# Test-time-training linear layer gated by a top-two expert mixture

A Trainium2 kernel in raw Bass, and a series of changes to it. Each change is traced through the code, then its result is given.

The kernel processes 256 tokens per batch in eight groups of 32, each split into two minibatches of 16, and updates an inner weight W after each minibatch but the last. VectorE runs the chain of minibatch steps, ScalarE supplies square roots and expert activations, GPSIMD multiplies gate by up and masks keys, and TensorE fills eight PSUM banks with projections, key-query tiles and expert matmuls. SLOTS spreads 32 expert slots over groups 1 to 7, so expert work fills the gaps of the serial W chain. KP, QP, A and several staging buffers have two halves that alternate by group. Named semaphores with running counts order the engines, including an engine's own reads of what it has just written.

## The inputs

The reference program's inputs, by name, type and shape:

~~~text
L0_attn_hidden_states: float32 [4, 256, 256]
L0_attn_position_ids: int32 [4, 256]
L0_attn_q_w: float32 [256, 256]
L0_attn_k_w: float32 [256, 256]
L0_attn_v_w: float32 [256, 256]
L0_attn_o_w: float32 [256, 256]
L0_attn_W1: float32 [32, 8, 8]
L0_attn_b1: float32 [32, 1, 8]
L0_attn_ttt_norm_weight: float32 [32, 8]
L0_attn_ttt_norm_bias: float32 [32, 8]
L0_attn_ttt_lr_weight: float32 [32, 1, 256]
L0_attn_ttt_lr_bias: float32 [32, 1]
L0_attn_learnable_token_idx: float32 [16]
L0_attn_post_norm_weight: float32 [256]
L0_attn_post_norm_bias: float32 [256]
L0_ffn_router_gate: float32 [8, 256]
L0_ffn_expert_gate_up: float32 [8, 256, 256]
L0_ffn_expert_down: float32 [8, 128, 256]
~~~

## The kernel

This version passes the check below. Parts that the changes do not touch are left out, as marked.

~~~python
import concourse.bass as bass
from concourse import mybir
from contextlib import ExitStack
F32 = mybir.dt.float32
U32 = mybir.dt.uint32
ALU = mybir.AluOpType
ACT = mybir.ActivationFunctionType
AX = mybir.AxisListType
P = 128
B, L, HS = 4, 256, 256
NH, HD, K = 32, 8, 16
NG = 8
GT = L // NG
KC = HS // P
HH = P // HD
C1 = HD + 1
NE, NI = 8, 128
NF = 2 * B
NS = NF * NE // 2
SLOTS = [0, 4, 5, 5, 5, 4, 5, 4]
SMALL_WIDTHS = dict(gam=HD, bet=HD, w0=C1 * HD, lrb=1, gam_row=HS, bet_row=HS, lti=K, inv=K, iota=NE, hmask=4,
                    cmask=4, mask_tok=GT, mask_last=GT, post_w=KC, post_b=KC, ident=P, sel=P)
SMALL, SMALL_N = {}, 0
for name, width in SMALL_WIDTHS.items():
    SMALL[name] = (SMALL_N, width)
    SMALL_N += width
EPS, EPS_IN = 1e-6, 1e-5
BR = P + 1
def build(nc, x_bt_d, x_tok_d, small_d, wkv_d, wq_d, wlr_d, wrt_d, gup_d, down_d, wo_d, out_d):
    wblk_d = nc.dram_tensor("w_blocks", [B * KC * BR, P], F32, kind="Internal")
    grad_d = nc.dram_tensor("grad_rows", [P, HS], F32, kind="Internal")
    with ExitStack() as ctx:
        def sb(name, shape, dt=F32):
            return ctx.enter_context(nc.sbuf_tensor(name, shape, dt))
        def sem(name):
            return ctx.enter_context(nc.semaphore(name))
        bank = [ctx.enter_context(nc.psum_tensor(f"bank{i}", [P, 512], F32)) for i in range(8)]
        x_bt = sb("x_bt", [P, NG, HS])
        small = sb("small", [P, SMALL_N])
        wkv = sb("wkv", [P, 2, KC, HS])
        wq = sb("wq", [P, KC, HS])
        wo = sb("wo", [P, KC, HS])
        wlr = sb("wlr", [P, KC, NH])
        wrt = sb("wrt", [P, KC, NE])
        gup = sb("gup", [P, KC, NE, 2 * NI])
        down = sb("down", [P, NE, HS])
        x_tok = sb("x_tok", [P, NF, HS])
        wk, wv = wkv[:, 0], wkv[:, 1]
        def part(name):
            a, n = SMALL[name]
            return small[:, a:a + n]
        ident, hmask, cmask, mask_tok, mask_last, iota, inv, lti = (
            part(k) for k in ("ident", "hmask", "cmask", "mask_tok", "mask_last", "iota", "inv", "lti"))
        sel = small[0:4, SMALL["sel"][0]:SMALL["sel"][0] + P]
        gam_row, bet_row = part("gam_row"), part("bet_row")
        gam, bet, w0, lrb = part("gam"), part("bet"), part("w0"), part("lrb")
        post_w, post_b = part("post_w"), part("post_b")
        xn = sb("xn", [P, NG, HS])
        xnT = sb("xnT", [P, KC, NG, P])
        xnL = sb("xnL", [P, KC, B, L])
        ones_row = sb("ones_row", [1, P])
        eps_in = sb("eps_in", [P, 1])
        eps = sb("eps", [P, 1])
        stats = sb("stats", [P, NG, 6])
        mv = sb("mv", [P, NG, 2])
        std_in = sb("std_in", [P, NG])
        rstd_in = sb("rstd_in", [P, NG])
        wt = sb("wt", [P, KC, HS])
        wtree = sb("wtree", [P, KC * HS // 2])
        grow = sb("grow", [P, HS])
        growtree = sb("growtree", [P, HS // 2])
        tok = sb("tok", [P, K])
        ntok = sb("ntok", [P, 1])
        mask = sb("mask", [P, GT])
        mask2 = sb("mask2", [P, GT])
        g2 = sb("g2", [P, HD])
        xkT = sb("xkT", [P, KC, NG, P])
        xqT = sb("xqT", [P, KC, B, L])
        xkm = sb("xkm", [P, 2, KC, B, 4, GT])
        KP = sb("KP", [P, 2, C1, GT])
        QP = sb("QP", [P, 2, HD, GT])
        eta = sb("eta", [P, NG * GT])
        sig = sb("sig", [P, NG * GT])
        W = sb("W", [P, 2, C1 * HD])
# ... lines 85 to 87 left out
        T = sb("T", [P, 5, HD * K])
        S = sb("S", [P, 3, K])
# ... lines 90 to 101 left out
        A = sb("A", [P, 2, 4, KC * B * GT])
        wblk = sb("wblk", [P, 2, B * KC, P])
        biasr = sb("biasr", [4, B * HS])
        mx = sb("mx", [P, NF, 8])
        mi = sb("mi", [P, NF, 8], U32)
        mif = sb("mif", [P, NF, 2])
        gap = sb("gap", [P, NF])
        s12 = sb("s12", [P, 2, NF])
        oh = sb("oh", [P, 2, NF, NE])
        wexp = sb("wexp", [P, NF, NE])
        gate = sb("gate", [P, 2, 2, NI])
        upw = sb("upw", [P, 2, 2, NI])
        hh = sb("hh", [P, 2, 2, NI])
        hT = sb("hT", [P, 2, 2, P])
        G = sb("G", [P, NF, HS])
# ... lines 117 to 131 left out
        names = """x_a x_b small wkv wq wlr wrt gup down wo xt
            dve0 pool0 var std xn xnT xnTc kch kchc qch qchc eta etaT sig wt
            pair0 pair0T rows rowsc xqb route gap s12 wx rdve
            zero_w zero_d keys tile tile_done chain vrc rstd sg w w_saved w_loaded b_saved
            sgT sg_out sg_in sgp z0 z zh zc gu gact h hTp hT y g
            zg zv zs post0 ov os yn yTp yT o oc res fin out"""
        S_ = {n: sem("s_" + n) for n in names.split()}
        ROWS = slice(0, P)
        block = ctx.enter_context(nc.Block())
        def f_bank(f):
            return 4 + f % 2
        hmask8 = hmask.unsqueeze(1).unsqueeze(3).broadcast_to([P, B * NH // 4, 4, HD])
        @block.sync
        def _(sp):
# ... lines 146 to 155 left out
            def save_w(j):
                sp.wait_ge(S_["w"], 2 * j + 1)
                if j:
                    sp.wait_ge(S_["w_loaded"], 16 * j)
                sp.dma_start(bass.AP(wblk_d, 0, [[HD * P + HD, P], [P, HD], [1, HD]]),
                             W[:, 0, 0:HD * HD].rearrange("p (c d) -> p c d", d=HD)).then_inc(S_["w_saved"], 16)
            def load_w(j):
                sp.wait_ge(S_["w_saved"], 16 * (j + 1))
                if j >= 2:
                    sp.wait_ge(S_["z0"], j - 1)
                sp.dma_start(wblk[:, j % 2, :, :],
                             bass.AP(wblk_d, 0, [[P, P], [BR * P, B * KC], [1, P]])).then_inc(S_["w_loaded"], 16)
            def save_b(j):
                if j:
                    sp.wait_ge(S_["b_saved"], 16 * j)
                if j == 4:
                    sp.wait_ge(S_["zh"], 2)
                sp.dma_start(biasr[j % 4:j % 4 + 1, :].rearrange("p (q d) -> p q d", d=HD),
                             W[:, 0, HD * HD:]).then_inc(S_["b_saved"], 16)
            def save_grads(j):
                sp.wait_ge(S_["sgT"], j + 1)
                if j:
                    sp.wait_ge(S_["sg_in"], 64 * j)
                sp.dma_start(bass.AP(grad_d, 0, [[HS, P], [1, HS]]), sgT[:, :]).then_inc(S_["sg_out"], 16)
            def load_grads(j):
                sp.wait_ge(S_["sg_out"], 16 * (j + 1))
                if j >= 2:
                    sp.wait_ge(S_["sgp"], j - 1)
                for h in range(4):
                    sp.dma_start(sg4[GT * h:GT * h + GT, j % 2, :, :, :].rearrange("p b q d -> p b (q d)"),
                                 bass.AP(grad_d, NH // 4 * HD * h, [[HS, GT], [GT * HS, B], [1, NH // 4 * HD]])
                                 ).then_inc(S_["sg_in"], 16)
# ... lines 188 to 190 left out
            for j in range(NG):
# ... lines 192 to 199 left out
                if j == 3:
                    sp.dma_start(x_tok[:, :, :], x_tok_d).then_inc(S_["xt"], 16)
            for f in range(0, NF, 2):
                sp.wait_ge(S_["fin"], f + 2)
                sp.dma_start(out_d[:, f:f + 2, :], G[:, f:f + 2, :]).then_inc(S_["out"], 16)
            sp.wait_ge(S_["out"], 16 * NF // 2)
        @block.gpsimd
        def _(pool):
# ... lines 208 to 210 left out
            def link(ins):
                n[0] += 1
                ins.then_inc(S_["pool0"], 1)
                pool.wait_ge(S_["pool0"], n[0])
            def centre(full, tree, m):
                v = full.rearrange("p (m d) -> p m d", d=HD)
                t4 = tree.rearrange("p (m d) -> p m d", d=4)
                link(pool.tensor_tensor(t4, v[:, :, 0:4], v[:, :, 4:8], ALU.add))
                link(pool.tensor_tensor(t4[:, :, 0:2], t4[:, :, 0:2], t4[:, :, 2:4], ALU.add))
                link(pool.tensor_tensor(t4[:, :, 0:1], t4[:, :, 0:1], t4[:, :, 1:2], ALU.add))
                link(pool.tensor_scalar(t4[:, :, 0:1], t4[:, :, 0:1], -1.0 / HD, 0.0, ALU.mult, ALU.add))
                return pool.tensor_tensor(v, v, t4[:, :, 0:1].broadcast_to([P, m, HD]), ALU.add)
# ... lines 223 to 230 left out
            def masked_keys(j):
                pool.wait_ge(S_["kchc"], 2 + 2 * (j // 4))
                if j >= 2:
                    pool.wait_ge(S_["tile"], 5 * (j - 1))
                for h in range(4):
                    pool.tensor_scalar(xkm[:, j % 2, :, :, h, :],
                                       xkT[:, :, j, :].rearrange("p k (b t) -> p k b t", b=B),
                                       cmask[:, h:h + 1], 0.0, ALU.mult, ALU.add).then_inc(S_["keys"], 1)
            def hidden_product(i):
                pool.wait_ge(S_["gact"], 3 * (i + 1))
                if i >= 2:
                    pool.wait_ge(S_["hTp"], i - 1)
                pool.tensor_tensor(hh[:, i % 2, :, :], gate[:, i % 2, :, :], upw[:, i % 2, :, :],
                                   ALU.mult).then_inc(S_["h"], 1)
            def half_scale(u):
                for k in range(2):
                    pool.wait_ge(S_["zc"], 4 * u + 2 * k + 2)
                    pool.tensor_tensor(zg[:, k, :].rearrange("p (b c) -> p b c", c=HS),
                                       zc[:, u, 512 * k:512 * k + 512].rearrange("p (b c) -> p b c", c=HS),
                                       gam_row.unsqueeze(1).broadcast_to([P, 2, HS]), ALU.mult).then_inc(S_["zg"], 1)
            def pad_grads(j):
                pool.wait_ge(S_["sg_in"], 64 * (j + 1))
                if j >= 2:
                    pool.wait_ge(S_["z"], j - 1)
                pool.tensor_tensor(sgpad[:, j % 2, :, :, :, :].rearrange("p b q h d -> p (b q) h d"),
                                   sg4[:, j % 2, :, :, :].rearrange("p b q d -> p (b q) d").unsqueeze(2)
                                   .broadcast_to([P, B * NH // 4, 4, HD]),
                                   hmask8, ALU.mult).then_inc(S_["sgp"], 1)
            def first_half_gate():
                for f in range(4):
                    pool.wait_ge(S_["oc"], f + 1)
                    pool.tensor_tensor(G[:, f, :], zg[:, f // 2, HS * (f % 2):HS * (f % 2) + HS], G[:, f, :],
                                       ALU.mult).then_inc(S_["res"], 1)
            def half_residual(u):
                pool.wait_ge(S_["xt"], 16)
                for f in range(4 * u, 4 * u + 4):
                    pool.wait_ge(S_["res"], f + 1)
                    pool.tensor_tensor(G[:, f, :], G[:, f, :], x_tok[:, f, :], ALU.add).then_inc(S_["fin"], 1)
            slot = 0
            masked_keys(0)
            for j in range(NG):
# ... lines 272 to 278 left out
                if j == 5:
                    half_scale(0)
                for i in range(slot, slot + SLOTS[j] // 2):
                    hidden_product(i)
                if j:
                    pad_grads(j - 1)
                for i in range(slot + SLOTS[j] // 2, slot + SLOTS[j]):
                    hidden_product(i)
                slot += SLOTS[j]
                if j == 6:
                    first_half_gate()
# ... lines 290 to 294 left out
        def _(act):
            act.dma_start(small[:, :], small_d).then_inc(S_["small"], 16)
            act.dma_start(wkv[:, :, :, :], wkv_d).then_inc(S_["wkv"], 16)
            act.dma_start(wlr[:, :, :], wlr_d).then_inc(S_["wlr"], 16)
            def input_std(u):
                act.wait_ge(S_["var"], u + 1)
                if u == 0:
                    act.wait_ge(S_["dve0"], 2)
                act.activation(std_in[:, 4 * u:4 * u + 4], mv[:, 4 * u:4 * u + 4, 1], ACT.Sqrt,
                               bias=eps_in[:, 0:1]).then_inc(S_["std"], 1)
            def xn_out(u):
                for k in range(KC):
                    i = 2 * u + k
                    act.wait_ge(S_["xnT"], i + 1)
                    act.copy(xnT[:, k, 4 * u:4 * u + 4, :].rearrange("p j t -> p (j t)"), bank[4 + i][:, :]).then_inc(S_["xnTc"], 1)
            def channels_out(name, u):
                for hf in range(KC):
                    act.wait_ge(S_[name], 2 * u + hf + 1)
                    if name == "kch":
                        act.copy(xkT[:, hf, 4 * u:4 * u + 4, :].rearrange("p j t -> p (j t)"),
                                 bank[hf][:, :]).then_inc(S_["kchc"], 1)
                    else:
                        act.copy(xqT[:, hf, :, P * u:P * u + P].rearrange("p b (j t) -> p j b t", t=GT),
                                 bank[hf][:, :].rearrange("p (j b t) -> p j b t", j=4, b=B)).then_inc(S_["qchc"], 1)
            def rates(u):
                act.wait_ge(S_["etaT"], u + 1)
                act.activation(sig[:, P * u:P * u + P], eta[:, P * u:P * u + P], ACT.Sigmoid,
                               bias=lrb).then_inc(S_["sig"], 1)
            def query_rows(u):
                for i in range(2 * u, 2 * u + 2):
                    act.wait_ge(S_["rows"], i + 1)
                    act.copy(xqb[:, u, :, P * (i % 2):P * (i % 2) + P],
                             bank[4 + i % 2][:, :].rearrange("p (b c) -> p b c", b=B)).then_inc(S_["rowsc"], 1)
            def step_std(n):
                act.wait_ge(S_["vrc"], n + 1)
                act.activation(rr[:, 0, :], rr[:, 1, :], ACT.Sqrt).then_inc(S_["rstd"], 1)
            def expert_slot(i):
                f, e = divmod(i, 4)
                if i < NS:
                    bk = bank[4 + i % 2][:, :].rearrange("p (e g i) -> p e g i", e=2, g=2)
                    act.wait_ge(S_["gu"], i + 1)
                    if i >= 2:
                        act.wait_ge(S_["h"], i - 1)
                    act.activation(gate[:, i % 2, :, :], bk[:, :, 0, :], ACT.Silu).then_inc(S_["gact"], 1)
                    for r in range(2):
                        act.activation(upw[:, i % 2, r, :], bk[:, r, 1, :], ACT.Copy,
                                       scale=wexp[:, f, 2 * e + r:2 * e + r + 1]).then_inc(S_["gact"], 1)
                if 1 <= i <= NS:
                    act.wait_ge(S_["hTp"], i)
                    if i >= 3:
                        act.wait_ge(S_["y"], i - 2)
                    act.copy(hT[:, (i - 1) % 2, :, :].rearrange("p e t -> p (e t)"), bank[6][:, 0:2 * P]).then_inc(S_["hT"], 1)
                if i >= 5 and e == 1:
                    act.wait_ge(S_["y"], i - 1)
                    act.activation(G[:, f - 1, :], bank[7][:, 0:HS], ACT.Silu).then_inc(S_["g"], 1)
            def preload_sqrt():
                act.activation(warm[:, :], eps[:, :], ACT.Sqrt)
            def half_out(u):
                for k in range(2):
                    act.wait_ge(S_["zh"], 2 * u + k + 1)
                    if u:
                        act.wait_ge(S_["zv"], k + 1)
                    act.activation(zsq[:, k, :], bank[k][:, :], ACT.Square).then_inc(S_["zc"], 1)
                    act.copy(zc[:, u, 512 * k:512 * k + 512], bank[k][:, :]).then_inc(S_["zc"], 1)
            def half_norm(u):
                for k in range(2):
                    act.wait_ge(S_["zv"], 2 * u + k + 1)
                    act.activation(zs[:, k, :], zv[:, k, :], ACT.Sqrt, bias=eps[:, 0:1], scale=1.0 / HD).then_inc(S_["zs"], 1)
                for k in range(2):
                    act.wait_ge(S_["ov"], 2 * u + k + 1)
                    act.activation(osd[:, 2 * k:2 * k + 2], omv[:, 2 * k:2 * k + 2, 1], ACT.Sqrt,
                                   bias=eps[:, 0:1]).then_inc(S_["os"], 1)
            def half_project(u):
                for f in range(4 * u, 4 * u + 4):
                    act.wait_ge(S_["yTp"], f + 1)
                    if f >= 2:
                        act.wait_ge(S_["o"], f - 1)
                    for k in range(KC):
                        act.activation(yT[:, f % 2, k, :], bank[f_bank(f)][:, P * k:P * k + P], ACT.Identity,
                                       scale=post_w[:, k:k + 1], bias=post_b[:, k:k + 1]).then_inc(S_["yT"], 1)
                    if not u:
                        act.wait_ge(S_["yn"], 4)
                        act.wait_ge(S_["o"], f + 1)
                        act.copy(zg[:, f // 2, HS * (f % 2):HS * (f % 2) + HS], bank[f_bank(f)][:, 256:512]
                                 ).then_inc(S_["oc"], 1)
            input_std(0)
            input_std(1)
            xn_out(0)
            channels_out("kch", 0)
            rates(0)
            xn_out(1)
            channels_out("qch", 0)
            preload_sqrt()
            step_std(0)
            for k in range(KC):
                for u in range(2):
                    act.copy(xnL[:, k, :, P * u:P * u + P].rearrange("p b (j t) -> p j b t", t=GT),
                             xnT[:, k, 4 * u:4 * u + 4, :].rearrange("p j (b t) -> p j b t", b=B)).then_inc(S_["xnTc"], 1)
            channels_out("kch", 1)
            query_rows(0)
            step_std(1)
            channels_out("qch", 1)
            query_rows(1)
            rates(1)
            act.wait_ge(S_["gap"], 1)
            act.activation(s12[:, 0, :], gap[:, :], ACT.Sigmoid).then_inc(S_["s12"], 1)
            act.activation(s12[:, 1, :], gap[:, :], ACT.Sigmoid, scale=-1.0).then_inc(S_["s12"], 1)
            preload_sqrt()
            slot = 0
            for j in range(1, NG):
                for m in range(2):
                    step_std(2 * j + m)
                    if j == 1 and m == 0:
                        act.wait_ge(S_["wx"], 1)
                    for i in range(slot + m * (SLOTS[j] // 2), slot + (SLOTS[j] // 2 if m == 0 else SLOTS[j])):
                        expert_slot(i)
                    if j == 4 and m == 1:
                        half_out(0)
                    if j == 5 and m == 1:
                        half_norm(0)
                    if j == 6 and m == 1:
                        half_project(0)
                    if j + m < NG:
                        preload_sqrt()
                slot += SLOTS[j]
            expert_slot(NS)
            expert_slot(NS + 1)
            half_out(1)
            half_norm(1)
            half_project(1)
        @block.vector
        def _(v):
            n0 = [0]
            def link(ins, semaphore=S_["dve0"], count=n0):
                count[0] += 1
                ins.then_inc(semaphore, 1)
                v.wait_ge(semaphore, count[0])
            link(v.memset(eps_in[:, :], EPS_IN))
            link(v.memset(eps[:, :], EPS))
            def input_stats(u):
                v.wait_ge(S_["x_b" if u else "x_a"], 16)
                for j in range(4 * u, 4 * u + 4):
                    ins = v.bn_stats(stats[:, j, :], x_bt[:, j, :])
                link(ins)
                for j in range(4 * u, 4 * u + 4):
                    ins = v.bn_aggr(mv[:, j, :], stats[:, j, :])
                ins.then_inc(S_["var"], 1)
            def input_norm(u):
                v.wait_ge(S_["std"], u + 1)
                link(v.reciprocal(rstd_in[:, 4 * u:4 * u + 4], std_in[:, 4 * u:4 * u + 4]))
                for j in range(4 * u, 4 * u + 4):
                    v.tensor_scalar(xn[:, j, :], x_bt[:, j, :], mv[:, j, 0:1], rstd_in[:, j:j + 1],
                                    ALU.subtract, ALU.mult).then_inc(S_["xn"], 1)
# ... lines 448 to 465 left out
            def rates_to_pairs(u):
                v.wait_ge(S_["eta"], u + 1)
                v.transpose(eta[:, P * u:P * u + P], bank[7][:, P * u:P * u + P]).then_inc(S_["etaT"], 1)
            def group_to_pairs(ring, bk):
                v.transpose(KP[:, ring, 0:HD, :],
                            bk[:, 0:256].rearrange("p (h c) -> p c h", c=HD))
                return v.transpose(QP[:, ring, :, :],
                                   bk[:, 256:512].rearrange("p (h c) -> p c h", c=HD))
            r0 = [0]
            def route_gap():
                v.wait_ge(S_["route"], 1)
                logits = bank[7][:, 256:256 + NF * NE].rearrange("p (f e) -> p f e", e=NE)
                for f in range(NF):
                    ins = v.max(mx[:, f, :], logits[:, f, :])
                link(ins, S_["rdve"], r0)
                v.tensor_tensor(gap[:, :], mx[:, :, 0], mx[:, :, 1], ALU.subtract).then_inc(S_["gap"], 1)
                for f in range(NF):
                    ins = v.max_index(mi[:, f, :], mx[:, f, :], logits[:, f, :])
                link(ins, S_["rdve"], r0)
                link(v.tensor_copy(mif[:, :, :], mi[:, :, 0:2]), S_["rdve"], r0)
            def route_weights():
                for k in range(2):
                    link(v.tensor_tensor(oh[:, k, :, :], iota.unsqueeze(1).broadcast_to([P, NF, NE]),
                                         mif[:, :, k:k + 1].broadcast_to([P, NF, NE]), ALU.is_equal), S_["rdve"], r0)
                v.wait_ge(S_["s12"], 2)
                for k in range(2):
                    link(v.tensor_tensor(oh[:, k, :, :], oh[:, k, :, :],
                                         s12[:, k, :].unsqueeze(2).broadcast_to([P, NF, NE]), ALU.mult), S_["rdve"], r0)
                v.tensor_tensor(wexp[:, :, :], oh[:, 0, :, :], oh[:, 1, :, :], ALU.add).then_inc(S_["wx"], 1)
            mask_bc = mask[:, :].unsqueeze(1).broadcast_to([P, KC * B, GT])
            def take_tile(j, ring, i, last):
                bk = bank[2 + (5 * ring + i) % 2]
                v.wait_ge(S_["tile"], j * 5 + i + (0 if last else 1))
                if i == 0:
                    ins = group_to_pairs(1 - ring, bk)
                else:
                    ins = v.scalar_tensor_tensor(
                        out=A[:, ring, i - 1, :].rearrange("p (h t) -> p h t", t=GT),
                        in0=bk[:, 0:256].rearrange("p (h t) -> p h t", t=GT), scalar=1.0, in1=mask_bc,
                        op0=ALU.add, op1=ALU.mult)
                ins.then_inc(S_["tile_done"], 1)
            OPS = 16
            def minibatch(j, ring, m, fill, last=False):
                n = j * 2 + m
                Wn = W[:, m, :]
                kp, qn = KP[:, ring, :, K * m:K * m + K], QP[:, ring, :, K * m:K * m + K]
                sg_n = sig[:, bass.ds(j * GT + K * m, K)]
                chain = S_["chain"]
                done = lambda k: v.wait_ge(chain, n * OPS + k)
                dt = lambda a: a.rearrange("p (d t) -> p d t", d=HD)
                b3 = lambda a: a.unsqueeze(1).broadcast_to([P, HD, K])
                x, u, pq, ux, xx = (dt(T[:, i, :]) for i in range(5))
                v.wait_ge(S_["w"], n + 1)
                if m == 0 and (not isinstance(j, int) or j):
                    v.wait_ge(S_["tile_done"], 5 * (j - 1) + 1)
                v.tensor_tensor(pr1[:, :].rearrange("p (d t c) -> p d t c", d=HD, t=K),
                                kp.rearrange("p c t -> p t c").unsqueeze(1).broadcast_to([P, HD, K, C1]),
                                Wn.rearrange("p (c d) -> p d c", d=HD).unsqueeze(2).broadcast_to([P, HD, K, C1]),
                                ALU.mult).then_inc(chain, 1)
                fill(0)
                done(1)
                v.tensor_reduce(T[:, 0, :], pr1[:, :].rearrange("p (a c) -> p a c", c=C1), AX.X,
                                ALU.add).then_inc(chain, 1)
                done(2)
                v.tensor_tensor(xx, x, x, ALU.mult).then_inc(chain, 1)
                v.tensor_tensor(u, x, g2[:, :].unsqueeze(2).broadcast_to([P, HD, K]), ALU.mult).then_inc(chain, 1)
                done(3)
                v.tensor_reduce(sxx[:, :], xx.rearrange("p d t -> p t d"), AX.X, ALU.add).then_inc(chain, 1)
                v.tensor_tensor(pq, x, qn, ALU.mult).then_inc(chain, 1)
                done(5)
                v.tensor_scalar(var[:, :], sxx[:, :], 1.0 / HD, EPS, ALU.mult, ALU.add).then_inc(chain, 1)
                v.tensor_tensor(ux, x, u, ALU.mult).then_inc(chain, 1)
                done(7)
                v.reciprocal(rr[:, 1, :], var[:, :]).then_inc(S_["vrc"], 1)
                done(8)
                v.tensor_reduce(S[:, :, :], T[:, 1:4, :].rearrange("p k (d t) -> p k t d", d=HD), AX.X,
                                ALU.add).then_inc(chain, 1)
                fill(1)
                v.wait_ge(S_["rstd"], n + 1)
                v.tensor_tensor(cf[:, 3:0:-2, :], rr[:, :, :], sg_n.unsqueeze(1).broadcast_to([P, 2, K]),
                                ALU.mult).then_inc(chain, 1)
                done(9)
                v.tensor_tensor(rs[:, :, :], rr[:, :, :], S[:, 1:3, :], ALU.mult).then_inc(chain, 1)
                done(10)
                v.tensor_tensor(dt(hb[:, 2, :]), qn, b3(cf[:, 3, :]), ALU.mult).then_inc(chain, 1)
                done(11)
                v.tensor_tensor(S[:, 1, :], rs[:, 0, :], rs[:, 1, :], ALU.add).then_inc(chain, 1)
                done(13)
                v.scalar_tensor_tensor(out=cf[:, 2::-2, :], in0=S[:, 0:2, :], scalar=-1.0 / HD,
                                       in1=cf[:, 1:2, :].broadcast_to([P, 2, K]),
                                       op0=ALU.mult, op1=ALU.mult).then_inc(chain, 1)
                done(14)
                v.tensor_tensor(hb[:, 0:2, :].rearrange("p k (d t) -> p k d t", d=HD),
                                T[:, 0:2, :].rearrange("p k (d t) -> p k d t", d=HD),
                                cf[:, 0:2, :].unsqueeze(2).broadcast_to([P, 2, HD, K]), ALU.mult).then_inc(chain, 1)
                v.tensor_tensor(dt(hb[:, 3, :]), dt(hb[:, 2, :]), b3(cf[:, 2, :]), ALU.add).then_inc(chain, 1)
                done(15)
                v.tensor_tensor(dt(hb[:, 4, :]), dt(hb[:, 0, :]), dt(hb[:, 1, :]), ALU.add).then_inc(S_["sg"], 1)
                v.wait_ge(S_["sg"], 4 * n + 1)
                sg = sgb[:, :, K * m:K * m + K]
                v.tensor_tensor(sg, dt(hb[:, 4, :]), dt(hb[:, 3, :]), ALU.add).then_inc(S_["sg"], 1)
                if last:
                    v.wait_ge(S_["sg"], 4 * n + 2)
                    return
                v.wait_ge(S_["sg"], 4 * n + 2)
                v.tensor_tensor(pr2[:, :].rearrange("p (c d t) -> p c d t", c=C1, d=HD),
                                kp.unsqueeze(2).broadcast_to([P, C1, HD, K]),
                                sg.unsqueeze(1).broadcast_to([P, C1, HD, K]), ALU.mult).then_inc(S_["sg"], 1)
# ... lines 574 to 581 left out
                v.scalar_tensor_tensor(out=W[:, 1 - m, :], in0=dW[:, :], scalar=ntok[:, 0:1], in1=Wn,
                                       op0=ALU.mult, op1=ALU.add).then_inc(S_["w"], 1)
            def group(j, ring, between=None, last=False):
                plan = {(0, 0): 0, (0, 1): 1, (0, 2): 2, (1, 1): 3, (1, 2): 4}
                def filler(m):
                    def fill(i):
                        if (m, i) in plan and not (last and plan[m, i] == 0):
                            take_tile(j, ring, plan[m, i], last)
                    return fill
                minibatch(j, ring, 0, filler(0))
                if between:
                    between()
                minibatch(j, ring, 1, filler(1), last)
                if last:
                    take_tile(j, ring, 4, last)
                if not isinstance(j, int) or j:
                    v.wait_ge(S_["sg_out"], 16 * j)
                v.transpose(sgT[:, :].rearrange("p (x y d) -> p d y x", x=4, d=HD),
                            sgb[:, :, :].rearrange("p d t -> p (d t)")).then_inc(S_["sgT"], 1)
            def half_post(u):
                p0 = post_count
                for k in range(2):
                    v.wait_ge(S_["zc"], 4 * u + 2 * k + 1)
                    v.tensor_reduce(zv[:, k, :], zsq[:, k, :].rearrange("p (a d) -> p a d", d=HD), AX.X,
                                    ALU.add).then_inc(S_["zv"], 1)
                for k in range(2):
                    v.wait_ge(S_["zs"], 2 * u + k + 1)
                    link(v.reciprocal(zr[:, k, :], zs[:, k, :]), S_["post0"], p0)
                    v.wait_ge(S_["zg"], 2 * u + k + 1)
                    link(v.tensor_tensor(o[:, k, :].rearrange("p (a d) -> p a d", d=HD),
                                         zg[:, k, :].rearrange("p (a d) -> p a d", d=HD),
                                         zr[:, k, :].unsqueeze(2).broadcast_to([P, 64, HD]), ALU.mult), S_["post0"], p0)
                    v.wait_ge(S_["xqb"], 2)
                    link(v.tensor_tensor(o[:, k, :], o[:, k, :],
                                         xqb[:, u, 2 * k:2 * k + 2, :].rearrange("p b c -> p (b c)"), ALU.add), S_["post0"], p0)
                    for b in range(2):
                        ins = v.bn_stats(ostat[:, 2 * k + b, :], o[:, k, HS * b:HS * b + HS])
                    link(ins, S_["post0"], p0)
                    for b in range(2):
                        ins = v.bn_aggr(omv[:, 2 * k + b, :], ostat[:, 2 * k + b, :])
                    ins.then_inc(S_["ov"], 1)
                for k in range(2):
                    v.wait_ge(S_["os"], 2 * u + k + 1)
                    link(v.reciprocal(ors[:, 2 * k:2 * k + 2], osd[:, 2 * k:2 * k + 2]), S_["post0"], p0)
                    for b in range(2):
                        i = 2 * k + b
                        v.tensor_scalar(yn[:, u, i, :], o[:, k, HS * b:HS * b + HS], omv[:, i, 0:1], ors[:, i:i + 1],
                                        ALU.subtract, ALU.mult).then_inc(S_["yn"], 1)
            def half_gate(u):
                for f in range(4 * u, 4 * u + 4):
                    v.wait_ge(S_["o"], f + 1)
                    v.wait_ge(S_["g"], f + 1)
                    v.tensor_tensor(G[:, f, :], bank[f_bank(f)][:, 256:512], G[:, f, :], ALU.mult).then_inc(S_["res"], 1)
            post_count = [0]
            rates_to_pairs(0)
            v.wait_ge(S_["pair0"], 1)
            group_to_pairs(0, bank[6]).then_inc(S_["pair0T"], 1)
            v.wait_ge(S_["sig"], 1)
            v.wait_ge(S_["pool0"], 2)
            v.wait_ge(S_["pair0T"], 1)
            group(0, 0, lambda: rates_to_pairs(1))
            route_gap()
            group(1, 1, route_weights)
            v.wait_ge(S_["sig"], 2)
            with v.Fori(0, 4, 2) as i:
                group(i + 2, 0)
                group(i + 3, 1)
            half_post(0)
            group(6, 0)
            group(7, 1, last=True)
            half_post(1)
            half_gate(1)
        @block.tensor
        def _(pe):
            pe.wait_ge(S_["small"], 16)
            def xn_channels(u):
                for k in range(KC):
                    for jj in range(4):
                        j = 4 * u + jj
                        pe.wait_ge(S_["xn"], j + 1)
                        ins = pe.transpose(bank[4 + 2 * u + k][:, P * jj:P * jj + P], xn[:, j, P * k:P * k + P], ident)
                    ins.then_inc(S_["xnT"], 1)
            def channels(w, base, u, name):
                for hf in range(KC):
                    for k in range(KC):
                        ins = pe.matmul(bank[base + hf][:, :], w[:, k, P * hf:P * hf + P],
                                        xnT[:, k, 4 * u:4 * u + 4, :].rearrange("p j t -> p (j t)"),
                                        start=(k == 0), stop=(k == KC - 1))
                    ins.then_inc(S_[name], 1)
            def rates(u):
                for j in range(4 * u, 4 * u + 4):
                    for k in range(KC):
                        ins = pe.matmul(bank[7][:, NH * j:NH * j + NH], xnT[:, k, j, :], wlr[:, k, :],
                                        start=(k == 0), stop=(k == KC - 1))
                ins.then_inc(S_["eta"], 1)
            def pair_rows(j, bk):
                for hf in range(KC):
                    pe.transpose(bk[:, P * hf:P * hf + P], xkT[:, hf, j, :], ident)
                for k in range(KC):
                    pe.matmul(bk[:, 256:512], xnT[:, k, j, :], wt[:, k, :], start=(k == 0), stop=False)
                return pe.matmul(bk[:, 256:512], ones_row[:, :], grow[0:1, :], start=False, stop=True)
            def tile(j, i):
                c = 5 * j + i
                bk = bank[2 + c % 2]
                if c >= 2:
                    pe.wait_ge(S_["tile_done"], c - 1 - (1 if c - 2 >= 5 * (NG - 1) else 0))
                if i == 0:
                    ins = pair_rows(j + 1, bk)
                else:
                    q = i - 1
                    pe.wait_ge(S_["keys"], 4 * (j + 1))
                    for hf in range(KC):
                        for b in range(B):
                            c0 = GT * (B * hf + b)
                            ins = pe.matmul(bk[:, c0:c0 + GT],
                                            xkm[32 * q:32 * q + 32, j % 2, hf, b, :, :].rearrange("p h t -> p (h t)"),
                                            xqT[32 * q:32 * q + 32, hf, b, GT * j:GT * j + GT], start=True, stop=True)
                ins.then_inc(S_["tile"], 1)
            def query_rows(u):
                pe.wait_ge(S_["qchc"], 2 * (u + 1))
                if u:
                    pe.wait_ge(S_["rowsc"], 2)
                for hf in range(KC):
                    for b in range(B):
                        ins = pe.transpose(bank[4 + hf][:, P * b:P * b + P], xqT[:, hf, b, P * u:P * u + P], ident)
                    ins.then_inc(S_["rows"], 1)
            def expert_slot(i):
                if i < NS:
                    f, e = divmod(i, 4)
                    u, b = divmod(f, B)
# ... lines 712 to 722 left out
                    ins.then_inc(S_["gu"], 1)
                if 1 <= i <= NS:
                    pe.wait_ge(S_["h"], i)
                    if i >= 2:
# ... lines 727 to 730 left out
                if i >= 2:
                    f, e = divmod(i - 2, 4)
                    pe.wait_ge(S_["hT"], i - 1)
                    if i == 2:
                        pe.wait_ge(S_["down"], 16)
                    if e == 0 and f:
                        pe.wait_ge(S_["g"], f)
                    for r in range(2):
                        ins = pe.matmul(bank[7][:, 0:HS], hT[:, i % 2, r, :], down[:, 2 * e + r, :],
                                        start=(e == 0 and r == 0), stop=(e == 3 and r == 1))
                    ins.then_inc(S_["y"], 1)
            def group_start(j):
# ... lines 743 to 748 left out
                for b in range(B):
                    for hf in range(KC):
                        c0 = HS * (b % 2) + P * hf
                        ins = pe.matmul(bank[b // 2][rows_j, c0:c0 + P], xqT[:, hf, b, GT * j:GT * j + GT],
                                        wblk[:, j % 2, KC * b + hf, :],
                                        start=(b % 2 == 0 and hf == 0), stop=False, skip_group_check=True)
                ins.then_inc(S_["z0"], 1)
            def group_end(j):
                pe.wait_ge(S_["sgp"], j + 1)
                pe.wait_ge(S_["tile_done"], 5 * (j + 1) - (1 if j == NG - 1 else 0))
                rows_j = slice(32 * (j % 4), 32 * (j % 4) + 32)
                for b in range(B):
# ... lines 761 to 768 left out
            def half_end(u):
                pe.wait_ge(S_["b_saved"], 64 * (u + 1))
                for k in range(2):
                    pe.matmul(bank[k][:, :], sel, biasr[:, 512 * k:512 * k + 512],
                              start=False, stop=True, skip_group_check=True).then_inc(S_["zh"], 1)
            def half_project(u):
                pe.wait_ge(S_["wo"], 16)
                pe.wait_ge(S_["gact"], 3 * (NS if u else slot))
                for f in range(4 * u, 4 * u + 4):
                    pe.wait_ge(S_["yn"], f + 1)
# ... lines 779 to 799 left out
            pair_rows(0, bank[6]).then_inc(S_["pair0"], 1)
            pe.wait_ge(S_["pair0T"], 1)
            xn_channels(1)
            pe.wait_ge(S_["wq"], 16)
# ... lines 804 to 817 left out
            pe.wait_ge(S_["etaT"], 2)
            for f in range(NF):
                u, b = divmod(f, B)
                for k in range(KC):
# ... lines 822 to 829 left out
            for j in range(1, NG):
                last = slot + SLOTS[j]
                tile(j, 1)
                tile(j, 2)
# ... lines 834 to 847 left out
                if j == 6:
                    half_project(0)
            expert_slot(NS)
            expert_slot(NS + 1)
            group_end(NG - 1)
            half_end(1)
            half_project(1)
def kernel(**inputs):
    import numpy as np
    import concourse.bacc as bacc
    from concourse.bass_utils import run_bass_kernel_spmd
    a = {k: np.ascontiguousarray(w) for k, w in inputs.items()}
    def in_major(w):
        return w.T.reshape(KC, P, -1).transpose(1, 0, 2)
    def rep(w):
        return np.broadcast_to(w.reshape(1, -1), (P, w.size))
    def pairs(w):
        return np.broadcast_to(w.reshape(1, NH, -1), (B, NH, w.size // NH)).reshape(P, -1)
    def half_tiles(x):
        return x.reshape(B, 2, P, HS).transpose(2, 1, 0, 3).reshape(P, NF, HS)
    x = a["L0_attn_hidden_states"]
    gu = a["L0_ffn_expert_gate_up"].reshape(NE, KC, P, NI, 2).transpose(2, 1, 0, 4, 3).reshape(P, KC, NE, 2 * NI)
# ... lines 870 to 894 left out
    aps = [nc.dram_tensor(k, w.shape, F32, kind="ExternalInput").ap() for k, w in arrays.items()]
    out = nc.dram_tensor("out", (P, NF, HS), F32, kind="ExternalOutput").ap()
# ... lines 897 to 900 left out
~~~

## The check

Each version is built for the chip and then run in the instruction-level simulator with its race detector on. The run must end, and the outputs must be finite and agree with the reference within bounds. A version can fail by a data race (a PSUM bank conflict among them), a semaphore race, a deadlock, NaN or inf, wrong values, a read of memory that it has not written, or a refusal by the build. The simulator fills memory that was never written with NaN and refuses most reads of bytes that still belong to an earlier tile.

## Change 1, to the kernel above

~~~diff
--- before.py
+++ after.py
@@ -516,8 +516,6 @@
                 b3 = lambda a: a.unsqueeze(1).broadcast_to([P, HD, K])
                 x, u, pq, ux, xx = (dt(T[:, i, :]) for i in range(5))
                 v.wait_ge(S_["w"], n + 1)
-                if m == 0 and (not isinstance(j, int) or j):
-                    v.wait_ge(S_["tile_done"], 5 * (j - 1) + 1)
                 v.tensor_tensor(pr1[:, :].rearrange("p (d t c) -> p d t c", d=HD, t=K),
                                 kp.rearrange("p c t -> p t c").unsqueeze(1).broadcast_to([P, HD, K, C1]),
                                 Wn.rearrange("p (c d) -> p d c", d=HD).unsqueeze(2).broadcast_to([P, HD, K, C1]),
@@ -638,14 +636,13 @@
             group_to_pairs(0, bank[6]).then_inc(S_["pair0T"], 1)
             v.wait_ge(S_["sig"], 1)
             v.wait_ge(S_["pool0"], 2)
-            v.wait_ge(S_["pair0T"], 1)
             group(0, 0, lambda: rates_to_pairs(1))
             route_gap()
             group(1, 1, route_weights)
             v.wait_ge(S_["sig"], 2)
-            with v.Fori(0, 4, 2) as i:
-                group(i + 2, 0)
-                group(i + 3, 1)
+            with v.Fori(2, 6, 2) as j:
+                group(j, 0)
+                group(j + 1, 1)
             half_post(0)
             group(6, 0)
             group(7, 1, last=True)
~~~

The change removes the tile_done wait in minibatch and the pair0T wait before group(0, 0), and makes v.Fori count j from 2 to 6. Two things are to be checked: whether group_to_pairs has finished writing KP[:, 0] and QP[:, 0] before the first minibatch reads them, and whether take_tile's transposes into KP and QP have finished before the next group's minibatch reads them.

`group_to_pairs(0, bank[6])` issues two VectorE transposes, first into KP[:, 0], then into QP[:, 0]; the second raises `pair0T`. VectorE next waits for `sig` 1, `pool0` 2 and, inside the first minibatch, `w` 1. `sig` 1 comes from ScalarE's rates(0) behind `etaT` 1, which `rates_to_pairs(0)` raises, and that transpose stands in front of the two. `pool0` counts GPSIMD instructions and `w` counts versions of W.

The product into `pr1` then reads `kp`, which is KP[:, 0], without having waited for its writer. The Trainium skill's VectorE page says that the drain after an operation does not make a same-engine read-after-write safe. This read is a data race. QP[:, 0] is first read by `pq`, after `done(1)` and `done(3)`, so it is covered.

Later groups are ordered. `take_tile` runs its transposes at `fill(0)`, and `done(2)` then waits for the reduce into T[:, 0, :], issued behind them on a strict FIFO queue. The next group's minibatch comes after that wait. The break is at the first group's read of KP.

Verdict: it fails with a data race.

Result: the version failed with a data race.

~~~text
RaceCondition: Single-core race (core 0)
READ(KP) without proper synchronization with prior op WRITE(KP) which is DVE instruction #40, but this READ is only synchronized with DVE instructions through #39.
Prior Instruction I-937 : DVE StreamTranspose wait:S[s_pair0]>=1 out=[dt.float32@KP_set:[[576, 128], [1, 256]]] in=[dt.float32@bank6_set:[[512, 128], [1, 8], [8, 32]]] 
Current Instruction I-942 : DVE TensorTensor wait:S[s_w]>=1 out=[dt.float32@pr1_set:[[1152, 128], [1, 1152]]] in=[dt.float32@KP_set:[[576, 128], [0, 8], [1, 16], [32, 9]], dt.float32@W_set:[[144, 128], [1, 8], [0, 16], [8, 9]]] op=AluOpType.mult  update:S[s_chain]++1
~~~

## Change 2, to the kernel above

~~~diff
--- before.py
+++ after.py
@@ -516,8 +516,6 @@
                 b3 = lambda a: a.unsqueeze(1).broadcast_to([P, HD, K])
                 x, u, pq, ux, xx = (dt(T[:, i, :]) for i in range(5))
                 v.wait_ge(S_["w"], n + 1)
-                if m == 0 and (not isinstance(j, int) or j):
-                    v.wait_ge(S_["tile_done"], 5 * (j - 1) + 1)
                 v.tensor_tensor(pr1[:, :].rearrange("p (d t c) -> p d t c", d=HD, t=K),
                                 kp.rearrange("p c t -> p t c").unsqueeze(1).broadcast_to([P, HD, K, C1]),
                                 Wn.rearrange("p (c d) -> p d c", d=HD).unsqueeze(2).broadcast_to([P, HD, K, C1]),
@@ -643,9 +641,9 @@
             route_gap()
             group(1, 1, route_weights)
             v.wait_ge(S_["sig"], 2)
-            with v.Fori(0, 4, 2) as i:
-                group(i + 2, 0)
-                group(i + 3, 1)
+            with v.Fori(2, 6, 2) as j:
+                group(j, 0)
+                group(j + 1, 1)
             half_post(0)
             group(6, 0)
             group(7, 1, last=True)
~~~

The change removes the tile_done wait at the start of minibatch and makes v.Fori count j directly from 2 to 6. Two things are to be checked: whether the remaining waits order group_to_pairs' writes of KP and QP before the next group's first read of them, and whether each wait count and sig slice computed from j has the value it had with i + 2 and i + 3.

For group 0, the QP transpose in `group_to_pairs(0, bank[6])` raises `pair0T`, and `v.wait_ge(S_["pair0T"], 1)` still stands before `group(0, 0, ...)`. The KP transpose is ahead of it on VectorE's queue, which is strict FIFO. For every later group, the transposes run in `take_tile` at `fill(0)` of the preceding group's first minibatch. Right after, the reduce into T[:, 0, :] raises `chain` to n * 16 + 2 and `done(2)` waits for it, so both transposes have finished. The next group's `pr1` product is issued after that wait and all the waits of two minibatches, so the writes precede its reads.

`v.Fori(0, 4, 2)` gave i = 0, 2, hence groups 2, 3, 4, 5 through i + 2 and i + 3. `v.Fori(2, 6, 2)` gives j = 2, 4, hence the same four through j and j + 1. So n = j * 2 + m still runs from 4 to 11, the `tile` wait in group 2 still starts at 11, and `sig` slices still run from column 64 to 192 in steps of 16. The `sg_out` waits stay at 32, 48, 64 and 80.

Verdict: it passes the check.

Result: the version passed the check.

## Change 3, on top of change 2

~~~diff
--- before.py
+++ after.py
@@ -382,6 +382,7 @@
             xn_out(0)
             channels_out("kch", 0)
             rates(0)
+            input_std(1)
             xn_out(1)
             channels_out("qch", 0)
             preload_sqrt()
@@ -516,6 +517,8 @@
                 b3 = lambda a: a.unsqueeze(1).broadcast_to([P, HD, K])
                 x, u, pq, ux, xx = (dt(T[:, i, :]) for i in range(5))
                 v.wait_ge(S_["w"], n + 1)
+                if m == 0 and (not isinstance(j, int) or j):
+                    v.wait_ge(S_["tile_done"], 5 * j - 4)
                 v.tensor_tensor(pr1[:, :].rearrange("p (d t c) -> p d t c", d=HD, t=K),
                                 kp.rearrange("p c t -> p t c").unsqueeze(1).broadcast_to([P, HD, K, C1]),
                                 Wn.rearrange("p (c d) -> p d c", d=HD).unsqueeze(2).broadcast_to([P, HD, K, C1]),
~~~

The change adds a call input_std(1) between rates(0) and xn_out(1), and a minibatch wait for tile_done at 5 * j - 4. Two things are to be checked: whether the added call's write of std_in[:, 4:8] is ordered against the reciprocal in input_norm(1), and whether the tile_done count is reached once the group's KP and QP are written.

The first two ScalarE calls raise `std` to 1 and 2, the counts that input_norm(0) and input_norm(1) wait for. The added input_std(1) finds `var` at 2, computes the same Sqrt from the same mv, and raises `std` to 3. It stands behind rates(0), which waits for `etaT` 1, raised by `rates_to_pairs(0)`. From that line to `half_gate(1)` the vector program is printed call by call: pair transposes, groups, routing and the closing stages. Input normalisation lies ahead of it on VectorE's strict FIFO queue. So `etaT` 1 follows the reciprocal's read of std_in[:, 4:8], and with it the earlier write that `std` 2 announced. The rewrite is ordered after both.

The count 5 * j - 4 equals 5 * (j - 1) + 1: 1 for group 1, 31 for group 7. `plan` gives each group before the last five `take_tile` calls, each raising `tile_done` once, and item 0 writes KP and QP for the group after. Count 5 * (j - 1) + 1 is group j - 1's item 0, carried by the QP transpose behind the KP one. VectorE issued it before reaching group j, so the wait is met.

Verdict: it passes the check.

Result: the version passed the check.

## Change 4, on top of change 3

~~~diff
--- before.py
+++ after.py
@@ -382,7 +382,6 @@
             xn_out(0)
             channels_out("kch", 0)
             rates(0)
-            input_std(1)
             xn_out(1)
             channels_out("qch", 0)
             preload_sqrt()
~~~

The change removes the input_std(1) call that stands between rates(0) and xn_out(1), leaving the one that follows input_std(0). Two things are to be checked: whether S_["std"] still reaches each count that input_norm waits for, with std_in[:, 4:8] written by then, and whether xn_out(1)'s own wait on S_["xnT"] orders its reads of bank[6] and bank[7] after the transposes.

ScalarE's activations begin with input_std(0) and input_std(1). The first waits for `var` 1 and `dve0` 2, writes std_in[:, 0:4] and raises `std` to 1. The second waits for `var` 2, writes std_in[:, 4:8] and raises `std` to 2. On VectorE, input_norm(u) waits for `std` u + 1, so the counts asked for are 1 and 2, each reached with its four columns written. The removed call rewrote the same columns and raised a third count, which neither wait needs.

xn_out(1) takes i = 2 and 3, waits for `xnT` 3 and 4, and reads bank[6] and bank[7]. xn_channels(0) accounts for counts 1 and 2. xn_channels(1) writes bank[4 + 2 * 1 + k], which is bank[6] then bank[7], with four transposes each, and the fourth carries the increment. The Trainium skill's TensorE page says that matmuls complete in program order and that a transpose is a matmul, so counts 3 and 4 cover all four. Before these transposes TensorE passes `pair0T` 1, which follows VectorE's reads of the rates in bank[7] and the rows in bank[6]. The reads in xn_out(1) thus need only their own wait.

Verdict: it passes the check.

Result: the version passed the check.
